# A change to a kernel

A Trainium2 kernel in Tile for eight cores. Each change is traced through the code before it is run; then its result is given, and at the end why.

## The inputs

From the reference program:

~~~python
kernel_name = 'mk_decoder_postln_d1_seqx_r4_8b5b1a'
~~~

The reference program's inputs, by name, type and shape, before any split over the cores:

~~~text
x: bfloat16 [16, 256, 256]
ctx_768: bfloat16 [16, 256, 192]
L0_attn_mu_k: bfloat16 [256]
L0_attn_mu_v: bfloat16 [256]
L0_attn_mu_r: bfloat16 [256]
L0_attn_Wk: bfloat16 [256, 256]
L0_attn_Wv: bfloat16 [256, 256]
L0_attn_Wr: bfloat16 [256, 256]
L0_attn_W_out: bfloat16 [256, 256]
L0_attn_w: bfloat16 [256]
L0_attn_u: bfloat16 [256]
L0_xattn_Wq: bfloat16 [256, 256]
L0_xattn_bq: bfloat16 [256]
L0_xattn_Wk: bfloat16 [192, 256]
L0_xattn_bk: bfloat16 [256]
L0_xattn_Wv: bfloat16 [192, 256]
L0_xattn_bv: bfloat16 [256]
L0_xattn_Wo: bfloat16 [256, 256]
L0_xattn_bo: bfloat16 [256]
L0_ffn_w_gate: bfloat16 [16, 256]
L0_ffn_w1_e: bfloat16 [16, 128, 256]
L0_ffn_w3_e: bfloat16 [16, 128, 256]
L0_ffn_w2_e: bfloat16 [16, 256, 128]
L0_ffn_w1_s: bfloat16 [256, 256]
L0_ffn_w3_s: bfloat16 [256, 256]
L0_ffn_w2_s: bfloat16 [256, 256]
~~~

## The kernel

This version passes the check below. Parts that the changes do not touch are left out, as marked.

~~~python
from contextlib import ExitStack
import concourse.bass as bass
import concourse.tile as tile
from concourse import mybir
from concourse.libnrt import PhysicalAddress, logical_to_physical_core_id
from concourse.masks import make_identity
BF = mybir.dt.bfloat16
F32 = mybir.dt.float32
ALU = mybir.AluOpType
ACTF = mybir.ActivationFunctionType
AX = mybir.AxisListType
CORES = ("core_a", "core_b", "hbm")
POOL, PE, ACT, DVE = (mybir.EngineType.Pool, mybir.EngineType.PE, mybir.EngineType.Activation, mybir.EngineType.DVE)
def input_shard_spec():
    return {
        "x": (None, CORES, None),
        "ctx_768": (CORES, None, None),
        "L0_ffn_w1_e": (CORES, None, None),
        "L0_ffn_w3_e": (CORES, None, None),
        "L0_ffn_w2_e": (CORES, None, None),
    }
def kernel(tc, ins, outs):
    nc = tc.nc
    out = outs[0]
    G = [list(range(8))]
    I = {k.replace("L0_", ""): v[tuple(slice(None) for _ in v.shape)] for k, v in ins.items()}
    with ExitStack() as es:
        con = es.enter_context(tc.sbuf_pool(name="con", bufs=1))
        wk = es.enter_context(tc.sbuf_pool(name="wk", bufs=2))
        nc.scalar.preload_act_table_set("natural_log_exp_and_others")
        vec = con.tile([16, 256], BF, name="vec")
        nc.vector.memset(vec[:], 0.0)
        ident = con.tile([128, 128], BF, name="ident")
        nc.vector.memset(ident[:], 1.0)
        kM = con.tile([128, 2, 8, 512], BF, name="kM")
        vaug = con.tile([128, 4, 16, 17], BF, name="vaug")
        low = con.tile([128, 4, 4], F32, name="low")
        upp = con.tile([128, 4, 4], F32, name="upp")
        with tc.manual_schedule(engines={POOL}):
            for m, n in enumerate(("attn_mu_k", "attn_mu_v", "attn_mu_r")):
                nc.gpsimd.dma_start(out=vec[m:m + 1, :], in_=I[n].unsqueeze(0))
            nc.gpsimd.affine_select(out=ident[:], in_=ident[:], pattern=[[-1, 128]], base=0, channel_multiplier=1,
                                    compare_op=ALU.is_equal, fill=0.0)
            nc.gpsimd.memset(vaug[:, :, :, 16:17], 1.0)
            nc.gpsimd.memset(low[:], 0.0)
            nc.gpsimd.memset(upp[:], 0.0)
            for i in range(4):
                if i > 0:
                    nc.gpsimd.memset(low[:, i, 0:i], 1.0)
                if i < 3:
                    nc.gpsimd.memset(upp[:, i, i + 1:4], 1.0)
            nc.gpsimd.memset(kM[:].rearrange("p c h k -> p (c h k)").bitcast(F32), 0.0)
        wz = con.tile([128, 512], BF, name="wz")
        nc.vector.memset(wz[:], 0.0)
        xin = con.tile([128, 4, 256], BF, name="xin")
        nc.sync.dma_start(out=xin[:], in_=I["x"].rearrange("t (b i) d -> (t b) i d", i=4))
        wa = con.tile([128, 4, 2, 256], BF, name="wa")
        for m, n in enumerate(("attn_Wk", "attn_Wv", "attn_Wr", "attn_W_out")):
            (nc.scalar, nc.sync)[m % 2].dma_start(out=wa[:, m], in_=I[n].rearrange("(o p) d -> p o d", p=128))
            if m == 1:
                nc.sync.dma_start(out=vec[3:4, :], in_=I["attn_w"].unsqueeze(0))
            if m == 2:
                nc.scalar.dma_start(out=vec[4:5, :], in_=I["attn_u"].unsqueeze(0))
        for m, n in enumerate(("xattn_bq", "xattn_bk", "xattn_bv", "xattn_bo")):
            nc.sync.dma_start(out=vec[5 + m:6 + m, :], in_=I[n].unsqueeze(0))
        ctx = con.tile([128, 4, 192], BF, name="ctx")
        nc.sync.dma_start(out=ctx[:], in_=I["ctx_768"].rearrange("b (k p) d -> p (b k) d", p=128))
        wkx = con.tile([128, 2, 256], BF, name="wkx")
        wvx = con.tile([128, 2, 256], BF, name="wvx")
        wqx = con.tile([128, 2, 256], BF, name="wqx")
        wox = con.tile([128, 2, 256], BF, name="wox")
        for t, n in ((wkx, "xattn_Wk"), (wvx, "xattn_Wv")):
            nc.sync.dma_start(out=t[:, 0], in_=I[n][0:128])
            nc.sync.dma_start(out=t[0:64, 1], in_=I[n][128:192])
        we1 = con.tile([128, 2, 256], BF, name="we1")
        we3 = con.tile([128, 2, 256], BF, name="we3")
        we2 = con.tile([128, 2, 2, 128], BF, name="we2")
        nc.sync.dma_start(out=we1[:], in_=I["ffn_w1_e"].rearrange("e f h -> f e h"))
        nc.sync.dma_start(out=we3[:], in_=I["ffn_w3_e"].rearrange("e f h -> f e h"))
        for e in range(2):
            nc.sync.dma_start(out=we2[:, e], in_=I["ffn_w2_e"][e].rearrange("(o p) f -> p o f", p=128))
        for t, n in ((wqx, "xattn_Wq"), (wox, "xattn_Wo")):
            nc.sync.dma_start(out=t[:], in_=I[n].rearrange("(c p) d -> p c d", p=128))
        wg = con.tile([16, 256], BF, name="wg")
        nc.sync.dma_start(out=wg[:], in_=I["ffn_w_gate"][:, :])
        wsh = con.tile([128, 3, 2, 256], BF, name="wsh")
        for m, n in enumerate(("ffn_w1_s", "ffn_w3_s", "ffn_w2_s")):
            nc.sync.dma_start(out=wsh[:, m], in_=I[n].rearrange("(o p) d -> p o d", p=128))
        mine = con.tile([128, 1536], BF, name="mine")
        wall = con.tile([128, 8, 1536], BF, name="wall")
        xs = con.tile([128, 2, 8, 2, 2, 16], BF, name="xs")
        xr = con.tile([128, 2, 8, 2, 2, 16], BF, name="xr")
        ysend = con.tile([128, 4, 256], BF, name="ysend")
        gat = con.tile([128, 4, 8, 256], BF, name="gat")
        xT = con.tile([128, 2, 32, 16], BF, name="xT")
        EK = con.tile([128, 2, 2, 2, 16, 17], BF, name="EK")
        nc.vector.memset(EK[:].rearrange("p h c k b t -> p (h c k b) t")[:, :, 0:1], 0.0)
        m01 = con.tile([128, 32, 17], BF, name="m01")
        nc.vector.memset(m01[:], 1.0)
        nc.vector.memset(m01[:, :, 0:1], 0.0)
        mhalf = con.tile([128, 1], F32, name="mhalf")
        nc.vector.memset(mhalf[:], -0.5)
        eb = con.tile([128, 16], F32, name="eb")
        nc.vector.memset(eb[:], 2.718281828459045)
        epsb = con.tile([128, 1], F32, name="epsb")
        nc.vector.memset(epsb[:], 1e-5)
        onec = con.tile([128, 1], BF, name="onec")
        nc.vector.memset(onec[:], 1.0)
        cc = es.enter_context(tc.collective(
            replica_groups=G, shared_outs=[wall[:], xr[:], gat[:]], sems=7))
        vT = con.tile([128, 2, 16], F32, name="vT")
        omu = con.tile([128, 2, 3], F32, name="omu")
        dec = con.tile([128, 2, 3], F32, name="dec")
        wT = con.tile([128, 3, 2, 256], BF, name="wT")
        w1 = con.tile([128, 3, 2, 256], BF, name="w1")
        w2 = con.tile([128, 3, 2, 256], BF, name="w2")
        wo = con.tile([128, 2, 256], BF, name="wo")
        amask = con.tile([128, 2, 544], F32, name="amask")
        S = con.tile([128, 2, 2, 544], F32, name="S")
        O = con.tile([128, 2, 2, 2, 256], BF, name="O")
        E = con.tile([128, 2, 512], F32, name="E")
        sgr = con.tile([128, 2, 512], BF, name="sgr")
        D = con.tile([128, 2, 512], F32, name="D")
        rd = con.tile([128, 2, 512], BF, name="rd")
        ns = con.tile([128, 2, 512], BF, name="ns")
        y = con.tile([128, 2, 2, 256], BF, name="y")
        ctxT = con.tile([128, 2, 512], BF, name="ctxT")
        wsT = con.tile([128, 3, 2, 256], BF, name="wsT")
        wgT = con.tile([128, 2, 16], BF, name="wgT")
        bvb = con.tile([128, 2], BF, name="bvb")
        boc = con.tile([128, 2], F32, name="boc")
        bqs = con.tile([128, 2], F32, name="bqs")
        kb = con.tile([128, 2, 512], BF, name="kb")
        def stat(p):
            mv = wk.tile([128, 2], F32, name="mv", tag="mv", bufs=6)
            st = wk.tile([128, 6], F32, name="st", tag="st", bufs=4)
            nc.vector.bn_stats(out=st[:], in_=p)
            nc.vector.bn_aggr(out=mv[:], in_=st[:])
            return mv
        def rstd(mv):
            rs = wk.tile([128, 1], F32, name="rs", tag="rs", bufs=6)
            nc.vector.tensor_scalar(out=rs[:], in0=mv[:, 1:2], scalar1=1e-5, scalar2=None, op0=ALU.add)
            nc.gpsimd.tensor_tensor(out=rs[:], in0=rs[:], in1=mhalf[:], op=ALU.pow)
            return rs
        def normalise(dst, p, mv, rs):
            nc.vector.tensor_scalar(out=dst, in0=p, scalar1=mv[:, 0:1], scalar2=rs[:], op0=ALU.subtract, op1=ALU.mult)
        es.enter_context(tc.manual_schedule(engines={PE}))
        with tc.psum_pool(name="psA", bufs=1) as ps, tc.manual_schedule(engines={ACT, DVE, POOL}):
            def trt(dt=BF):
                return ps.tile([128, 512 if dt == F32 else 1024], dt, name="tr", tag="tr", bufs=2)
            def mmt():
                return ps.tile([128, 512], F32, name="mm", tag="mm", bufs=6)
            def trm():
                return ps.tile([128, 1024], BF, name="trm", tag="mm", bufs=6)
# ... lines 155 to 163 left out
            def w_T(m):
                t = trm()
                for d in range(2):
                    for o in range(2):
                        nc.tensor.transpose(t[:, d * 256 + o * 128:d * 256 + (o + 1) * 128], wa[:, m, o, d * 128:(d + 1) * 128], ident[:])
                nc.scalar.copy(out=wT[:, m].rearrange("p d f -> p (d f)"), in_=t[:, 0:512])
            def w_out_T():
                t = trt()
                for d in range(2):
                    for o in range(2):
                        nc.tensor.transpose(t[:, d * 256 + o * 128:d * 256 + (o + 1) * 128], wa[:, 3, o, d * 128:(d + 1) * 128], ident[:])
                nc.scalar.copy(out=wo[:].rearrange("p c d -> p (c d)"), in_=t[:, 0:512])
            def ctx_T():
                for n, w in ((0, 128), (1, 64)):
                    t = trt()
                    for k in range(4):
                        nc.tensor.transpose(t[0:w, k * 128:(k + 1) * 128], ctx[:, k, n * 128:n * 128 + w], ident[:])
                    nc.scalar.copy(out=ctxT[0:w, n], in_=t[0:w, 0:512])
# ... lines 182 to 192 left out
            def mix(m):
                for d in range(2):
                    nc.vector.tensor_scalar(out=w1[:, m, d], in0=wT[:, m, d], scalar1=vT[:, d, m:m + 1], scalar2=None, op0=ALU.mult)
                    nc.vector.tensor_scalar(out=w2[:, m, d], in0=wT[:, m, d], scalar1=omu[:, d, m:m + 1], scalar2=None, op0=ALU.mult)
            def a_mask(c):
                nc.vector.tensor_scalar(out=amask[:, c], in0=m01[:].rearrange("p b t -> p (b t)"), scalar1=dec[:, c, 1:2], scalar2=None, op0=ALU.mult)
            pkvr = [[], []]
            def proj(h, m):
                p = mmt()
                pkvr[h].append(p)
                for c in range(2):
                    pc = p[:, c * 256:(c + 1) * 256].rearrange("p (b t) -> p b t", t=16)
                    for d, w in ((0, w1), (0, w2), (1, w2), (1, w1)):
                        prev = w is w2
                        nc.tensor.matmul(pc[:, :, 1:16] if prev else pc, lhsT=w[:, m, d, c * 128:(c + 1) * 128],
                                         rhs=xT[:, d, h * 16:(h + 1) * 16, 0:15 if prev else 16], start=d == 0 and not prev, stop=d == 1 and not prev)
            def exp_k(h):
                for c in range(2):
                    nc.scalar.activation(out=EK[:, h, c, 0, :, 1:17], in_=pkvr[h][0][:, c * 256:(c + 1) * 256].rearrange("p (b t) -> p b t", t=16), func=ACTF.Exp)
            def sig_r(h):
                nc.scalar.activation(out=E[:, h], in_=pkvr[h][2][:], func=ACTF.Exp, scale=-1.0)
                nc.scalar.activation(out=E[:, h], in_=E[:, h], func=ACTF.Ln, bias=1.0)
                nc.scalar.activation(out=sgr[:, h], in_=E[:, h], func=ACTF.Exp, scale=-1.0)
            def ekv(h, c):
                nc.vector.tensor_tensor(out=EK[:, h, c, 1, :, 1:17], in0=pkvr[h][1][:, c * 256:(c + 1) * 256].rearrange("p (b t) -> p b t", t=16),
                                        in1=EK[:, h, c, 0, :, 1:17], op=ALU.mult)
            def scan(h, c):
                nc.vector.tensor_tensor_scan(out=S[:, h, c], data0=amask[:, c], data1=EK[:, h, c].rearrange("p k b t -> p (k b t)"),
                                             initial=0.0, op0=ALU.mult, op1=ALU.add)
            def outs_(h, c):
                nc.vector.scalar_tensor_tensor(
                    out=O[:, h, c].rearrange("p k (b t) -> p (k b) t", t=16), in0=EK[:, h, c].rearrange("p k b t -> p (k b) t")[:, :, 1:17],
                    scalar=dec[:, c, 2:3], in1=S[:, h, c].rearrange("p (kb t) -> p kb t", t=17)[:, :, 0:16], op0=ALU.mult, op1=ALU.add)
            def ratio(h, c):
                f = slice(c * 256, (c + 1) * 256)
                nc.gpsimd.tensor_tensor(out=ns[:, h, f], in0=O[:, h, c, 1], in1=sgr[:, h, f], op=ALU.mult)
                nc.scalar.activation(out=D[:, h, f], in_=O[:, h, c, 0], func=ACTF.Ln)
                nc.scalar.activation(out=rd[:, h, f], in_=D[:, h, f], func=ACTF.Exp, scale=-1.0)
            def yy(h, c):
                f = slice(c * 256, (c + 1) * 256)
                nc.vector.tensor_tensor(out=y[:, h, c], in0=ns[:, h, f], in1=rd[:, h, f], op=ALU.mult)
            po = [[], []]
            ln1 = [[], []]
            x1 = con.tile([128, 2, 2, 256], BF, name="x1")
            def wout(h):
                for i in range(2):
                    p = mmt()
                    po[h].append(p)
                    q = p[:, 0:256]
                    for c in range(2):
                        nc.tensor.matmul(q, lhsT=y[:, h, c, i * 128:(i + 1) * 128], rhs=wo[:, c], start=c == 0, stop=False)
                    for c in range(2):
                        nc.tensor.matmul(q[:, c * 128:(c + 1) * 128], lhsT=xT[:, c, h * 16 + i * 8:h * 16 + i * 8 + 8].rearrange("p b t -> p (b t)"), rhs=ident[:], start=False, stop=c == 1)
            def ln1_stat(h):
                mv = wk.tile([128, 2, 2], F32, name="mv2", tag="mv2", bufs=2)
                rs = wk.tile([128, 2], F32, name="rs2", tag="rs2", bufs=2)
                sts = [wk.tile([128, 6], F32, name="st2", tag="st2", bufs=4) for _ in range(2)]
                for i in range(2):
                    nc.vector.bn_stats(out=sts[i][:], in_=po[h][i][:, 0:256])
                for i in range(2):
                    nc.vector.bn_aggr(out=mv[:, i], in_=sts[i][:])
                nc.scalar.activation(out=rs[:], in_=mv[:, :, 1], func=ACTF.Ln, bias=epsb[:])
                nc.scalar.activation(out=rs[:], in_=rs[:], func=ACTF.Exp, scale=-0.5)
                ln1[h] = (mv, rs)
            def ln1_norm(h):
                mv, rs = ln1[h]
                nb = wk.tile([128, 1], F32, name="nb", tag="nb", bufs=2)
                nc.vector.scalar_tensor_tensor(out=nb[:], in0=mv[:, 1, 0:1], scalar=-1.0, in1=rs[:, 1:2], op0=ALU.mult, op1=ALU.mult)
                nc.scalar.activation(out=x1[:, h, 1], in_=po[h][1][:, 0:256], func=ACTF.Identity, scale=rs[:, 1:2], bias=nb[:])
                nc.vector.tensor_scalar(out=x1[:, h, 0], in0=po[h][0][:, 0:256], scalar1=mv[:, 0, 0:1], scalar2=rs[:, 0:1], op0=ALU.subtract, op1=ALU.mult)
            def x1_send(h):
                ts = [trt(), trt()]
                for i in range(2):
                    for c in range(2):
                        nc.tensor.transpose(ts[i][:, c * 128:(c + 1) * 128], x1[:, h, i, c * 128:(c + 1) * 128], ident[:])
                for i in range(2):
                    eng = nc.scalar.copy if i else nc.vector.tensor_copy
                    eng(out=xs[:, h].rearrange("p s t c b -> p c (s t) b")[:, :, :, i * 8:(i + 1) * 8],
                        in_=ts[i][:, 0:256].rearrange("p (c b t) -> p c t b", c=2, t=16))
                cc.remote_dma_broadcast_einops(
                    xr[:, h].rearrange("p r t c b -> p r (t c b)"), xs[:, h].rearrange("p s t c b -> p s (t c b)"),
                    remote_sem=cc.sems[1 + h], rearrange="R p S f -> S p R f")
            def k_proj():
                for c in range(2):
                    p = trt(F32)
                    nc.tensor.matmul(p[:], lhsT=wkx[:, 0, c * 128:(c + 1) * 128], rhs=ctxT[:, 0], start=True, stop=False)
                    nc.tensor.matmul(p[:], lhsT=wkx[0:64, 1, c * 128:(c + 1) * 128], rhs=ctxT[0:64, 1], start=False, stop=True)
                    nc.scalar.activation(out=kb[:, c], in_=p[:], func=ACTF.Identity, bias=vT[:, c, 6:7])
                for hh in range(8):
                    nc.sync.dma_start(out=kM[16 * hh:16 * hh + 16, :, hh, :], in_=kb[16 * hh:16 * hh + 16])
            vps = {}
            def v_proj(k2):
                p = vps[k2] = mmt()
                for j in range(2):
                    k = k2 * 2 + j
                    nc.tensor.matmul(p[:, j * 256:(j + 1) * 256], lhsT=ctxT[:, 0, k * 128:(k + 1) * 128], rhs=wvx[:, 0], start=True, stop=False)
                    nc.tensor.matmul(p[:, j * 256:(j + 1) * 256], lhsT=ctxT[0:64, 1, k * 128:(k + 1) * 128], rhs=wvx[0:64, 1], start=False, stop=True)
            def v_out(k2):
                p = vps[k2]
                nc.scalar.copy(out=vaug[:, k2 * 2:k2 * 2 + 2, :, 0:16].rearrange("p k h d -> p (k h) d"), in_=p[:].rearrange("p (h d) -> p h d", d=16))
            def experts_T(e):
                t = trt()
                for k in range(2):
                    nc.tensor.transpose(t[:, k * 128:(k + 1) * 128], we1[:, e, k * 128:(k + 1) * 128], ident[:])
                    nc.tensor.transpose(t[:, 256 + k * 128:256 + (k + 1) * 128], we3[:, e, k * 128:(k + 1) * 128], ident[:])
                    nc.tensor.transpose(t[:, 512 + k * 128:512 + (k + 1) * 128], we2[:, e, k], ident[:])
                nc.scalar.copy(out=mine[:, e * 768:(e + 1) * 768], in_=t[:, 0:768])
            def bias_col():
                nc.vector.tensor_copy(out=bvb[:], in_=vT[:, :, 7])
                nc.vector.tensor_scalar(out=bqs[:], in0=vT[:, :, 5], scalar1=0.25, scalar2=None, op0=ALU.mult)
                p = trt(F32)
                for c in range(2):
                    for k in range(2):
                        nc.tensor.matmul(p[:, c:c + 1], lhsT=wox[:, k, c * 128:(c + 1) * 128], rhs=bvb[:, k:k + 1], start=k == 0, stop=k == 1)
                nc.vector.tensor_tensor(out=boc[:], in0=p[:, 0:2], in1=vT[:, :, 8], op=ALU.add)
            mix(0)
            proj(0, 0)
            exp_k(0)
# ... lines 311 to 313 left out
            mix(2)
            proj(0, 2)
            w_out_T()
            ekv(0, 0)
            scan(0, 0)
            proj(1, 0)
            sig_r(0)
# ... lines 321 to 363 left out
        qT = con.tile([128, 2, 2, 256], BF, name="qT")
        on = con.tile([128, 4, 256], BF, name="on")
        oT = con.tile([128, 4, 2, 128], BF, name="oT")
        x2 = con.tile([128, 4, 256], BF, name="x2")
        x2T = con.tile([128, 4, 2, 128], BF, name="x2T")
        xcp = con.tile([128, 2, 2, 256], BF, name="xcp")
        rec = con.tile([128, 4, 16], F32, name="rec")
        wB = con.tile([128, 4, 16, 128], BF, name="wB")
        ez = con.tile([128, 4, 16], F32, name="ez")
        comb = con.tile([128, 4, 16], BF, name="comb")
        o_ = out.rearrange("(r t) (h p) d -> t h p r d", t=2, p=128)
        with tc.psum_pool(name="psX", bufs=1, reuse_waits="tile") as ps:
            P = {"ps": ps}
            def bank2():
                return ps.tile([128, 2, 512], F32, name="b2", tag="b2", bufs=2)
            def bank1(tag="b1"):
                return P["ps"].tile([128, 512], F32, name=tag, tag=tag, bufs=2)
            def misc(dt=F32):
                return P["ps"].tile([128, 512 if dt == F32 else 1024], dt, name="misc", tag="misc", bufs=2)
            for c in range(2):
# ... lines 384 to 389 left out
                if c == 0:
                    nc.vector.tensor_scalar(out=q, in0=pq[:, 0], scalar1=0.25, scalar2=bqs[:, 0:1], op0=ALU.mult, op1=ALU.add)
                else:
                    nc.scalar.activation(out=q, in_=pq[:, 0], func=ACTF.Identity, scale=0.25, bias=bqs[:, 1:2])
            for b in range(2):
                for c in range(2):
                    nc.gpsimd.tensor_scalar(out=xcp[:, b, c, :].rearrange("p (r h q) -> p r h q", r=8, h=2),
                                            in0=xr[:, :, :, b, c, :].rearrange("p h r q -> p r h q"), scalar1=boc[:, c:c + 1], scalar2=None, op0=ALU.add)
            def shared_T(m):
                t = misc(BF)
                if m == 3:
                    for c in range(2):
                        nc.tensor.transpose(t[:, c * 16:(c + 1) * 16], wg[:, c * 128:(c + 1) * 128], ident[0:16, 0:16])
                    nc.vector.tensor_copy(out=wgT[:].rearrange("p c e -> p (c e)"), in_=t[:, 0:32])
                    return
                for k in range(2):
                    for o in range(2):
                        nc.tensor.transpose(t[:, k * 256 + o * 128:k * 256 + (o + 1) * 128], wsh[:, m, o, k * 128:(k + 1) * 128], ident[:])
                nc.vector.tensor_copy(out=wsT[:, m].rearrange("p k f -> p (k f)"), in_=t[:, 0:512])
            opt, ptt, accs = {}, {}, {}
            def scores(n):
                u, c, g = n // 4, n % 4 // 2, n % 2
                b, qt = u // 2, u % 2
                sc = bank2()
                for i in range(4):
                    for kt in range(2):
                        nc.tensor.matmul(sc[:, i // 2, (i % 2) * 256 + kt * 128:(i % 2) * 256 + (kt + 1) * 128],
                                         lhsT=kM[:, c, 4 * g + i, b * 256 + kt * 128:b * 256 + (kt + 1) * 128],
                                         rhs=qT[:, c, b, qt * 128:(qt + 1) * 128], start=True, stop=True)
                pt = wk.tile([128, 4, 2, 128], BF, name="pt", tag="pt", bufs=4)
                nc.scalar.activation(out=pt[:].rearrange("p i k q -> p (i k q)"), in_=sc[:].rearrange("p a q -> p (a q)"), func=ACTF.Exp)
                ptt[n] = pt
            def pv(n):
                u, c, g = n // 4, n % 4 // 2, n % 2
                if n % 4 == 0:
                    opt[u] = bank1()
                op = opt[u][:, 0:272].rearrange("p (h d) -> p h d", d=17)
                for i in range(4):
                    hh = c * 8 + 4 * g + i
                    for kt in range(2):
                        nc.tensor.matmul(op[:, hh, :], lhsT=ptt[n][:, i, kt, :], rhs=vaug[:, u // 2 * 2 + kt, hh, :], start=kt == 0, stop=kt == 1)
                if n % 4 == 3:
                    nc.vector.reciprocal(out=rec[:, u], in_=op[:, :, 16])
                    nc.vector.tensor_tensor(out=on[:, u].rearrange("p (h d) -> p h d", d=16), in0=op[:, :, 0:16],
                                            in1=rec[:, u].unsqueeze(2).to_broadcast([128, 16, 16]), op=ALU.mult)
            def post_a(u):
                t = misc(BF)
                for c in range(2):
                    nc.tensor.transpose(t[:, c * 128:(c + 1) * 128], on[:, u, c * 128:(c + 1) * 128], ident[:])
                (nc.scalar.copy if u == 3 else nc.vector.tensor_copy)(out=oT[:, u].rearrange("p c q -> p (c q)"), in_=t[:, 0:256])
            def post_b(u):
                b, qt = u // 2, u % 2
                p = misc()
                q = p[:, 0:256]
                for c in range(2):
                    nc.tensor.matmul(q, lhsT=oT[:, u, c], rhs=wox[:, c], start=c == 0, stop=False)
                for c in range(2):
                    nc.tensor.matmul(q[:, c * 128:(c + 1) * 128], lhsT=xcp[:, b, c, qt * 128:(qt + 1) * 128], rhs=ident[:], start=False, stop=c == 1)
                mv = stat(q)
                normalise(x2[:, u], q, mv, rstd(mv))
            def post_c(u):
                t = misc(BF)
                for c in range(2):
                    nc.tensor.transpose(t[:, c * 128:(c + 1) * 128], x2[:, u, c * 128:(c + 1) * 128], ident[:])
                (nc.scalar.copy if u >= 2 else nc.vector.tensor_copy)(out=x2T[:, u].rearrange("p c q -> p (c q)"), in_=t[:, 0:256])
            def gate_z(u, on_pool=False):
                z = misc()
                for c in range(2):
                    nc.tensor.matmul(z[:, 0:16], lhsT=x2T[:, u, c], rhs=wgT[:, c], start=c == 0, stop=c == 1)
                if u < 3 and not on_pool:
                    nc.scalar.activation(out=ez[:, u], in_=z[:, 0:16], func=ACTF.Exp, scale=-1.0)
                else:
                    nc.vector.tensor_scalar(out=ez[:, u], in0=z[:, 0:16], scalar1=-1.0, scalar2=None, op0=ALU.mult)
                    nc.gpsimd.tensor_tensor(out=ez[:, u], in0=eb[:], in1=ez[:, u], op=ALU.pow)
            def gate_a(u):
                def tmp(shape, name):
                    return wk.tile(shape, F32, name=name, tag=name, bufs=3)
                V = nc.vector
                s, hi, lo, h3, gs = tmp([128, 16], "s"), tmp([128, 4, 2], "hi"), tmp([128, 4, 2], "lo"), tmp([128, 4, 3], "h3"), tmp([128, 4], "gs")
                df, bt, rank, msd, rp = tmp([128, 4, 4], "df"), tmp([128, 4, 8], "bt"), tmp([128, 4], "rank"), tmp([128, 20], "msd"), tmp([128, 20], "rp")
                top, ws, sel = tmp([128, 8], "top"), tmp([128, 1], "ws"), tmp([128, 16], "sel")
                s4 = s[:].rearrange("p (g e) -> p g e", e=4)
                return [
                    lambda: V.memset(msd[:, 16:20], 2.0),
                    lambda: V.tensor_scalar(out=ez[:, u], in0=ez[:, u], scalar1=1.0, scalar2=None, op0=ALU.add),
                    lambda: V.reciprocal(out=s[:], in_=ez[:, u]),
                    lambda: V.tensor_tensor(out=hi[:], in0=s4[:, :, 0:2], in1=s4[:, :, 2:4], op=ALU.max),
                    lambda: V.tensor_tensor(out=lo[:], in0=s4[:, :, 0:2], in1=s4[:, :, 2:4], op=ALU.min),
                    lambda: V.tensor_tensor(out=h3[:, :, 2], in0=hi[:, :, 0], in1=hi[:, :, 1], op=ALU.add),
                    lambda: V.tensor_tensor(out=h3[:, :, 0:2], in0=hi[:], in1=lo[:], op=ALU.add),
                    lambda: V.tensor_reduce(out=gs[:], in_=h3[:], axis=AX.X, op=ALU.max),
                    lambda: V.tensor_tensor(out=df[:], in0=gs[:].unsqueeze(1).to_broadcast([128, 4, 4]), in1=gs[:].unsqueeze(2).to_broadcast([128, 4, 4]), op=ALU.subtract),
                    lambda: V.scalar_tensor_tensor(out=bt[:, :, 0:4], in0=df[:], scalar=0.0, in1=low[:], op0=ALU.is_ge, op1=ALU.mult),
                    lambda: V.scalar_tensor_tensor(out=bt[:, :, 4:8], in0=df[:], scalar=0.0, in1=upp[:], op0=ALU.is_gt, op1=ALU.mult),
                    lambda: V.tensor_reduce(out=rank[:], in_=bt[:], axis=AX.X, op=ALU.add),
                    lambda: V.scalar_tensor_tensor(out=msd[:, 0:16].rearrange("p (g e) -> p g e", e=4), in0=rank[:].unsqueeze(2).to_broadcast([128, 4, 4]),
                                                   scalar=1.5, in1=s4, op0=ALU.is_lt, op1=ALU.mult),
                    lambda: V.max(out=top[:], in_=msd[:]),
                    lambda: V.tensor_reduce(out=ws[:], in_=top[:, 4:8], axis=AX.X, op=ALU.add),
                    lambda: V.match_replace(out=rp[:], in_to_replace=top[:], in_values=msd[:], imm_value=-1.0),
                    lambda: V.tensor_scalar(out=ws[:], in0=ws[:], scalar1=1e-6, scalar2=None, op0=ALU.add),
                    lambda: V.scalar_tensor_tensor(out=sel[:], in0=rp[:, 0:16], scalar=0.0, in1=s[:], op0=ALU.is_lt, op1=ALU.mult),
                    lambda: V.reciprocal(out=ws[:], in_=ws[:]),
                    lambda: V.tensor_scalar(out=comb[:, u], in0=sel[:], scalar1=ws[:], scalar2=None, op0=ALU.mult),
                ]
            cTs = {}
            def gate_b(u, redo=False):
                t = misc(BF)
                nc.tensor.transpose(t[0:16, 0:128], comb[:, u], ident[:])
                cT = wk.tile([16, 128], BF, name="cT", tag="cT", bufs=2)
                nc.vector.tensor_copy(out=cT[:], in_=t[0:16, 0:128])
                cTs[u] = cT
                if u:
                    cD = nc.dram_tensor(f"cD{u}{redo}", [16, 128], BF)
                    nc.sync.dma_start(out=cD[:, :], in_=cT[:])
                    nc.sync.dma_start(out=wB[:, u], in_=cD[:, :].unsqueeze(0).to_broadcast([128, 16, 128]))
            def gate_c(u, q):
                p = misc()
                for i in range(4):
                    e = 4 * q + i
                    nc.tensor.matmul(p[:, i * 128:(i + 1) * 128], lhsT=ident[0:16, e:e + 1].to_broadcast([16, 128]), rhs=cTs[u][:], start=True, stop=True)
                nc.scalar.copy(out=wB[:, u, 4 * q:4 * q + 4].rearrange("p e q -> p (e q)"), in_=p[:])
            hs = {}
            def up(u, q):
                n = 2 if q < 0 else 4
                gu = [bank1("g"), bank1("u")]
                for m in range(2):
                    for i in range(n):
                        for k in range(2):
                            if q < 0:
                                l = wsT[:, m, k, i * 128:(i + 1) * 128]
                            else:
                                r, o = 2 * q + i // 2, i % 2 * 768 + m * 256 + k * 128
                                l = wall[:, r, o:o + 128]
                            nc.tensor.matmul(gu[m][:, i * 128:(i + 1) * 128], lhsT=l, rhs=x2T[:, u, k], start=k == 0, stop=k == 1)
                return gu
            def act(u, q, gu, h=None):
                w = 256 if q < 0 else 512
                sg = wk.tile([128, 512], BF, name="sg", tag="sg", bufs=3)
                nc.scalar.activation(out=sg[:, 0:w], in_=gu[0][:, 0:w], func=ACTF.Silu)
                if h is None:
                    h = hs[u, q] = wk.tile([128, 512], BF, name="h", tag="h", bufs=3)
                if q < 0:
                    nc.vector.tensor_tensor(out=h[:, 0:w], in0=gu[1][:, 0:w], in1=sg[:, 0:w], op=ALU.mult)
                    return
                uw = wk.tile([128, 512], BF, name="uw", tag="uw", bufs=3)
                nc.vector.tensor_tensor(out=uw[:], in0=gu[1][:], in1=wB[:, u, 4 * q:4 * q + 4].rearrange("p e q -> p (e q)"), op=ALU.mult)
                pop(2)
                nc.vector.tensor_tensor(out=h[:], in0=uw[:], in1=sg[:], op=ALU.mult)
            def down(u, q):
                if q < 0:
                    if u not in accs:
                        accs[u] = bank1()
                    nc.tensor.matmul(accs[u][:, 0:256], lhsT=ident[:], rhs=x2[:, u], start=True, stop=False)
                for i in range(2 if q < 0 else 4):
                    w2t = wsT[:, 2, i] if q < 0 else wall[:, 2 * q + i // 2, i % 2 * 768 + 512:i % 2 * 768 + 768]
                    nc.tensor.matmul(accs[u][:, 0:256], lhsT=hs[u, q][:, i * 128:(i + 1) * 128], rhs=w2t, start=False, stop=q == 3 and i == 3)
            def send(u):
                cc.remote_dma_broadcast_einops(gat[:, u], ysend[:, u], remote_sem=cc.sems[3 + u], repeat="R p f -> S p R f")
                cc.wait_inc(cc.sems[3 + u], 16, acquire=[gat[:, u]])
                if u < 3:
                    nc.sync.dma_start(out=o_[u // 2, u % 2], in_=gat[:, u])
                else:
                    for j in range(2):
                        (nc.sync, nc.scalar)[j].dma_start(out=o_[u // 2, u % 2, :, j * 4:(j + 1) * 4], in_=gat[:, u, j * 4:(j + 1) * 4])
            def finish(u):
                v = {}
                def a():
                    v["mv"] = mv = stat(accs[u][:, 0:256])
                    v["rs"] = rs = rstd(mv)
                    v["nb"] = nb = wk.tile([128, 1], F32, name="nb3", tag="nb3", bufs=2)
                    nc.gpsimd.tensor_tensor(out=nb[:], in0=mv[:, 0:1], in1=rs[:], op=ALU.mult)
                    nc.gpsimd.tensor_scalar(out=nb[:], in0=nb[:], scalar1=-1.0, scalar2=None, op0=ALU.mult)
                def b():
                    nc.scalar.activation(out=ysend[:, u], in_=accs[u][:, 0:256], func=ACTF.Identity, scale=v["rs"][:], bias=v["nb"][:])
                    send(u)
                def c():
                    normalise(ysend[:, u], accs[u][:, 0:256], v["mv"], v["rs"])
                    send(u)
                def a3():
                    v["mv"] = stat(accs[u][:, 0:256])
                    v["rs"] = rstd(v["mv"])
                return [a, b] if u < 3 else [a3, c]
            def true_max_attention():
                qf, kf = qT[:].rearrange("p c b q -> p (c b q)"), kM[:].rearrange("p c h k -> p (c h k)")
                vf, of = vaug[:].rearrange("p k h d -> p (k h d)"), on[:].rearrange("p u d -> p (u d)")
                ds = bass.ds
                kw = dict(hint_engines=())
                with tc.For_i(0, 2, **kw) as b, tc.For_i(0, 2, **kw) as qt, tc.For_i(0, 2, **kw) as c, tc.For_i(0, 8, **kw) as h:
                    qs = wk.tile([128, 128], BF, name="qs", tag="qs", bufs=1)
                    ks = wk.tile([128, 256], BF, name="ks", tag="ks", bufs=1)
                    vs = wk.tile([128, 2, 17], BF, name="vs", tag="vs", bufs=1)
                    nc.vector.tensor_copy(out=qs[:], in_=qf[:, ds(c * 512 + b * 256 + qt * 128, 128)])
                    nc.vector.tensor_copy(out=ks[:], in_=kf[:, ds(c * 4096 + h * 512 + b * 256, 256)])
                    for kt in range(2):
                        nc.vector.tensor_copy(out=vs[:, kt], in_=vf[:, ds(b * 544 + kt * 272 + c * 136 + h * 17, 17)])
                    p = misc()
                    nc.tensor.matmul(p[:, 0:256], lhsT=qs[:], rhs=ks[:], start=True, stop=True)
                    sb = wk.tile([128, 256], F32, name="sb", tag="sb", bufs=1)
                    nc.vector.tensor_scalar(out=sb[:], in0=p[:, 0:256], scalar1=1e4, scalar2=-1e4, op0=ALU.min, op1=ALU.max)
                    mx = wk.tile([128, 1], F32, name="mx", tag="mx", bufs=1)
                    nc.vector.tensor_reduce(out=mx[:], in_=sb[:], axis=AX.X, op=ALU.max)
                    nc.vector.tensor_scalar(out=sb[:], in0=sb[:], scalar1=mx[:], scalar2=None, op0=ALU.subtract)
                    pb = wk.tile([128, 256], BF, name="pb", tag="pb", bufs=1)
                    nc.scalar.activation(out=pb[:], in_=sb[:], func=ACTF.Exp)
                    t = misc(BF)
                    for kt in range(2):
                        nc.tensor.transpose(t[:, kt * 128:(kt + 1) * 128], pb[:, kt * 128:(kt + 1) * 128], ident[:])
                    pbT = wk.tile([128, 256], BF, name="pbT", tag="pbT", bufs=1)
                    nc.vector.tensor_copy(out=pbT[:], in_=t[:, 0:256])
                    o = misc()
                    for kt in range(2):
                        nc.tensor.matmul(o[:, 0:17], lhsT=pbT[:, kt * 128:(kt + 1) * 128], rhs=vs[:, kt], start=kt == 0, stop=kt == 1)
                    nc.vector.reciprocal(out=mx[:], in_=o[:, 16:17])
                    nc.vector.tensor_scalar(out=of[:, ds(b * 512 + qt * 256 + c * 128 + h * 16, 16)], in0=o[:, 0:16], scalar1=mx[:], scalar2=None, op0=ALU.mult)
            def redo():
                true_max_attention()
                for u in range(4):
                    post_a(u)
                    post_b(u)
                    if u < 3:
                        post_c(u)
                        gate_z(u, True)
                    if u < 2:
                        for g in gate_a(u):
                            g()
                        gate_b(u, True)
                for q in range(4):
                    gate_c(0, q)
                for u, q in ffn[0:3]:
                    act(u, q, up(u, q), hs[u, q])
            queue = []
            def pop(k):
                for _ in range(k):
                    if queue:
                        queue.pop(0)()
            def safe_count():
                ok = con.tile([128, 64], F32, name="ok")
                n = con.tile([128, 1], F32, name="nok")
                nb = con.tile([128, 1], BF, name="nokb")
                cnt = con.tile([1, 1], mybir.dt.int32, name="cnt")
                r = rec[:].rearrange("p u h -> p (u h)")
                nc.vector.tensor_scalar(out=ok[:], in0=r, scalar1=1e25, scalar2=None, op0=ALU.is_le)
                nc.vector.scalar_tensor_tensor(out=ok[:], in0=r, scalar=1e-30, in1=ok[:], op0=ALU.is_ge, op1=ALU.mult)
                nc.vector.tensor_reduce(out=n[:], in_=ok[:], axis=AX.X, op=ALU.add)
                nc.vector.tensor_copy(out=nb[:], in_=n[:])
                return nb, cnt
            def count(nb, cnt):
                p = misc()
                nc.tensor.matmul(p[0:1, 0:1], lhsT=nb[:], rhs=onec[:], start=True, stop=True)
                nc.vector.tensor_copy(out=cnt[:], in_=p[0:1, 0:1])
                return cnt
            side, side2 = {}, {}
            for f, at in ((post_a, (6, 10, 14)), (post_b, (7, 11, 15)), (post_c, (9, 13)), (gate_z, (10, 14))):
                for u, n in enumerate(at):
                    side.setdefault(n, []).append((f, u))
            for m in range(4):
                side.setdefault(m + 1, []).append((shared_T, m))
            for n, f, u in ((0, post_a, 3), (1, gate_b, 1), (1, post_b, 3), (3, post_c, 3), (4, gate_z, 3)):
                side2.setdefault(n, []).append((f, u))
            for n in range(18):
                if n < 16:
                    scores(n)
                if n > 1:
                    pv(n - 2)
                for f, u in side.get(n, []):
                    f(u)
                    if f is gate_z:
                        for g in gate_a(u):
                            g()
            ok = safe_count()
        with tc.psum_pool(name="psG", bufs=1, reuse_waits="tile") as ps:
            P["ps"] = ps
            cc.wait_inc(cc.sems[0], 16, acquire=[wall[:]])
            ffn = [(0, -1), (1, -1)] + [(u, q) for u in range(2) for q in range(4)]
            ffn += [(2, -1), (3, -1)] + [(u, q) for u in range(2, 4) for q in range(4)]
            ready = []
            with tc.manual_schedule(engines={DVE}):
                gu0 = up(0, -1)
                gate_b(0)
                gu1 = up(1, -1)
                for q in range(4):
                    gate_c(0, q)
                act(0, -1, gu0)
                post_a(3)
                act(1, -1, gu1)
                post_c(2)
                gate_b(1)
                post_b(3)
                cnt = count(*ok)
                gate_z(2, True)
                act(0, 0, up(0, 0))
                rv = nc.values_load(cnt[:], engines=[PE, ACT, DVE, POOL, mybir.EngineType.SP], min_val=0, max_val=8192)
                with tc.If(rv != 8191, preferred_fallthrough_block=False):
                    redo()
                queue += gate_a(2) + [lambda: ready.append(2)]
                down(0, -1)
                down(1, -1)
                for n in range(3, len(ffn) + 1):
                    if n < len(ffn):
                        act(*ffn[n], up(*ffn[n]))
                    down(*ffn[n - 1])
                    if ffn[n - 1][1] == 3:
                        queue[0:0] = finish(ffn[n - 1][0])
                    if n == 3:
                        post_c(3)
                    if n == 4:
                        gate_z(3)
                    if n == 6:
                        queue += gate_a(3) + [lambda: ready.append(3)]
                    if ready:
                        gate_b(ready.pop())
                    pop(3 if n < len(ffn) else 9)
~~~

## The check

Each version is built for the chip and then run in the instruction-level simulator with its race detector on. The run must end, and the outputs must be finite and agree with the reference within bounds. A version can fail by a data race, a semaphore race, a deadlock, NaN or inf, wrong values, a read of memory that it has not written, or a refusal by the build. The simulator fills memory that was never written with NaN and refuses most reads of bytes that still belong to an earlier tile. Tile gives a tile its slot at its first write; tiles of one tag take their slots in the order in which the code first writes them, while other ready work may be reordered; a deadlock over slots is found when the kernel is built.

## Change 1, to the kernel above

~~~diff
--- before.py
+++ after.py
@@ -50,6 +50,8 @@
                 if i < 3:
                     nc.gpsimd.memset(upp[:, i, i + 1:4], 1.0)
             nc.gpsimd.memset(kM[:].rearrange("p c h k -> p (c h k)").bitcast(F32), 0.0)
+        vec2 = con.tile([16, 256], BF, name="vec2")
+        nc.vector.memset(vec2[:], 0.0)
         wz = con.tile([128, 512], BF, name="wz")
         nc.vector.memset(wz[:], 0.0)
         xin = con.tile([128, 4, 256], BF, name="xin")
@@ -62,7 +64,7 @@
             if m == 2:
                 nc.scalar.dma_start(out=vec[4:5, :], in_=I["attn_u"].unsqueeze(0))
         for m, n in enumerate(("xattn_bq", "xattn_bk", "xattn_bv", "xattn_bo")):
-            nc.sync.dma_start(out=vec[5 + m:6 + m, :], in_=I[n].unsqueeze(0))
+            nc.sync.dma_start(out=vec2[m:m + 1, :], in_=I[n].unsqueeze(0))
         ctx = con.tile([128, 4, 192], BF, name="ctx")
         nc.sync.dma_start(out=ctx[:], in_=I["ctx_768"].rearrange("b (k p) d -> p (b k) d", p=128))
         wkx = con.tile([128, 2, 256], BF, name="wkx")
@@ -109,6 +111,7 @@
         cc = es.enter_context(tc.collective(
             replica_groups=G, shared_outs=[wall[:], xr[:], gat[:]], sems=7))
         vT = con.tile([128, 2, 16], F32, name="vT")
+        vT2 = con.tile([128, 2, 16], F32, name="vT2")
         omu = con.tile([128, 2, 3], F32, name="omu")
         dec = con.tile([128, 2, 3], F32, name="dec")
         wT = con.tile([128, 3, 2, 256], BF, name="wT")
@@ -277,7 +280,7 @@
                     p = trt(F32)
                     nc.tensor.matmul(p[:], lhsT=wkx[:, 0, c * 128:(c + 1) * 128], rhs=ctxT[:, 0], start=True, stop=False)
                     nc.tensor.matmul(p[:], lhsT=wkx[0:64, 1, c * 128:(c + 1) * 128], rhs=ctxT[0:64, 1], start=False, stop=True)
-                    nc.scalar.activation(out=kb[:, c], in_=p[:], func=ACTF.Identity, bias=vT[:, c, 6:7])
+                    nc.scalar.activation(out=kb[:, c], in_=p[:], func=ACTF.Identity, bias=vT2[:, c, 1:2])
                 for hh in range(8):
                     nc.sync.dma_start(out=kM[16 * hh:16 * hh + 16, :, hh, :], in_=kb[16 * hh:16 * hh + 16])
             vps = {}
@@ -298,13 +301,13 @@
                     nc.tensor.transpose(t[:, 512 + k * 128:512 + (k + 1) * 128], we2[:, e, k], ident[:])
                 nc.scalar.copy(out=mine[:, e * 768:(e + 1) * 768], in_=t[:, 0:768])
             def bias_col():
-                nc.vector.tensor_copy(out=bvb[:], in_=vT[:, :, 7])
-                nc.vector.tensor_scalar(out=bqs[:], in0=vT[:, :, 5], scalar1=0.25, scalar2=None, op0=ALU.mult)
+                nc.vector.tensor_copy(out=bvb[:], in_=vT2[:, :, 2])
+                nc.vector.tensor_scalar(out=bqs[:], in0=vT2[:, :, 0], scalar1=0.25, scalar2=None, op0=ALU.mult)
                 p = trt(F32)
                 for c in range(2):
                     for k in range(2):
                         nc.tensor.matmul(p[:, c:c + 1], lhsT=wox[:, k, c * 128:(c + 1) * 128], rhs=bvb[:, k:k + 1], start=k == 0, stop=k == 1)
-                nc.vector.tensor_tensor(out=boc[:], in0=p[:, 0:2], in1=vT[:, :, 8], op=ALU.add)
+                nc.vector.tensor_tensor(out=boc[:], in0=p[:, 0:2], in1=vT2[:, :, 3], op=ALU.add)
             mix(0)
             proj(0, 0)
             exp_k(0)
@@ -314,6 +317,10 @@
             mix(2)
             proj(0, 2)
             w_out_T()
+            t = trt()
+            for c in range(2):
+                nc.tensor.transpose(t[:, c * 16:(c + 1) * 16], vec2[:, c * 128:(c + 1) * 128], ident[0:16, 0:16])
+            nc.scalar.copy(out=vT2[:].rearrange("p c v -> p (c v)"), in_=t[:, 0:32])
             ekv(0, 0)
             scan(0, 0)
             proj(1, 0)
@@ -371,6 +378,10 @@
         wB = con.tile([128, 4, 16, 128], BF, name="wB")
         ez = con.tile([128, 4, 16], F32, name="ez")
         comb = con.tile([128, 4, 16], BF, name="comb")
+        okm = con.tile([128, 64], F32, name="okm")
+        okn = con.tile([128, 1], F32, name="okn")
+        okb = con.tile([128, 1], BF, name="okb")
+        cnt = con.tile([1, 1], mybir.dt.int32, name="cnt")
         o_ = out.rearrange("(r t) (h p) d -> t h p r d", t=2, p=128)
         with tc.psum_pool(name="psX", bufs=1, reuse_waits="tile") as ps:
             P = {"ps": ps}
@@ -437,6 +448,11 @@
                 for c in range(2):
                     nc.tensor.transpose(t[:, c * 128:(c + 1) * 128], on[:, u, c * 128:(c + 1) * 128], ident[:])
                 (nc.scalar.copy if u == 3 else nc.vector.tensor_copy)(out=oT[:, u].rearrange("p c q -> p (c q)"), in_=t[:, 0:256])
+            def shift(mv, rs):
+                nb = wk.tile([128, 1], F32, name="nb3", tag="nb3", bufs=2)
+                nc.gpsimd.tensor_tensor(out=nb[:], in0=mv[:, 0:1], in1=rs[:], op=ALU.mult)
+                nc.gpsimd.tensor_scalar(out=nb[:], in0=nb[:], scalar1=-1.0, scalar2=None, op0=ALU.mult)
+                return nb
             def post_b(u):
                 b, qt = u // 2, u % 2
                 p = misc()
@@ -446,7 +462,11 @@
                 for c in range(2):
                     nc.tensor.matmul(q[:, c * 128:(c + 1) * 128], lhsT=xcp[:, b, c, qt * 128:(qt + 1) * 128], rhs=ident[:], start=False, stop=c == 1)
                 mv = stat(q)
-                normalise(x2[:, u], q, mv, rstd(mv))
+                rs = rstd(mv)
+                if u < 3:
+                    normalise(x2[:, u], q, mv, rs)
+                else:
+                    nc.scalar.activation(out=x2[:, u], in_=q, func=ACTF.Identity, scale=rs[:], bias=shift(mv, rs)[:])
             def post_c(u):
                 t = misc(BF)
                 for c in range(2):
@@ -456,7 +476,7 @@
                 z = misc()
                 for c in range(2):
                     nc.tensor.matmul(z[:, 0:16], lhsT=x2T[:, u, c], rhs=wgT[:, c], start=c == 0, stop=c == 1)
-                if u < 3 and not on_pool:
+                if u < 2 and not on_pool:
                     nc.scalar.activation(out=ez[:, u], in_=z[:, 0:16], func=ACTF.Exp, scale=-1.0)
                 else:
                     nc.vector.tensor_scalar(out=ez[:, u], in0=z[:, 0:16], scalar1=-1.0, scalar2=None, op0=ALU.mult)
@@ -504,7 +524,7 @@
                     nc.sync.dma_start(out=cD[:, :], in_=cT[:])
                     nc.sync.dma_start(out=wB[:, u], in_=cD[:, :].unsqueeze(0).to_broadcast([128, 16, 128]))
             def gate_c(u, q):
-                p = misc()
+                p = misc() if q < 2 else bank1()
                 for i in range(4):
                     e = 4 * q + i
                     nc.tensor.matmul(p[:, i * 128:(i + 1) * 128], lhsT=ident[0:16, e:e + 1].to_broadcast([16, 128]), rhs=cTs[u][:], start=True, stop=True)
@@ -557,9 +577,7 @@
                 def a():
                     v["mv"] = mv = stat(accs[u][:, 0:256])
                     v["rs"] = rs = rstd(mv)
-                    v["nb"] = nb = wk.tile([128, 1], F32, name="nb3", tag="nb3", bufs=2)
-                    nc.gpsimd.tensor_tensor(out=nb[:], in0=mv[:, 0:1], in1=rs[:], op=ALU.mult)
-                    nc.gpsimd.tensor_scalar(out=nb[:], in0=nb[:], scalar1=-1.0, scalar2=None, op0=ALU.mult)
+                    v["nb"] = shift(mv, rs)
                 def b():
                     nc.scalar.activation(out=ysend[:, u], in_=accs[u][:, 0:256], func=ACTF.Identity, scale=v["rs"][:], bias=v["nb"][:])
                     send(u)
@@ -604,13 +622,12 @@
                     nc.vector.tensor_scalar(out=of[:, ds(b * 512 + qt * 256 + c * 128 + h * 16, 16)], in0=o[:, 0:16], scalar1=mx[:], scalar2=None, op0=ALU.mult)
             def redo():
                 true_max_attention()
-                for u in range(4):
+                for u in range(3):
                     post_a(u)
                     post_b(u)
-                    if u < 3:
+                    if u < 2:
                         post_c(u)
                         gate_z(u, True)
-                    if u < 2:
                         for g in gate_a(u):
                             g()
                         gate_b(u, True)
@@ -624,21 +641,17 @@
                     if queue:
                         queue.pop(0)()
             def safe_count():
-                ok = con.tile([128, 64], F32, name="ok")
-                n = con.tile([128, 1], F32, name="nok")
-                nb = con.tile([128, 1], BF, name="nokb")
-                cnt = con.tile([1, 1], mybir.dt.int32, name="cnt")
                 r = rec[:].rearrange("p u h -> p (u h)")
-                nc.vector.tensor_scalar(out=ok[:], in0=r, scalar1=1e25, scalar2=None, op0=ALU.is_le)
-                nc.vector.scalar_tensor_tensor(out=ok[:], in0=r, scalar=1e-30, in1=ok[:], op0=ALU.is_ge, op1=ALU.mult)
-                nc.vector.tensor_reduce(out=n[:], in_=ok[:], axis=AX.X, op=ALU.add)
-                nc.vector.tensor_copy(out=nb[:], in_=n[:])
-                return nb, cnt
-            def count(nb, cnt):
+                return [
+                    lambda: nc.vector.tensor_scalar(out=okm[:], in0=r, scalar1=1e25, scalar2=None, op0=ALU.is_le),
+                    lambda: nc.vector.scalar_tensor_tensor(out=okm[:], in0=r, scalar=1e-30, in1=okm[:], op0=ALU.is_ge, op1=ALU.mult),
+                    lambda: nc.vector.tensor_reduce(out=okn[:], in_=okm[:], axis=AX.X, op=ALU.add),
+                    lambda: nc.vector.tensor_copy(out=okb[:], in_=okn[:]),
+                ]
+            def count():
                 p = misc()
-                nc.tensor.matmul(p[0:1, 0:1], lhsT=nb[:], rhs=onec[:], start=True, stop=True)
+                nc.tensor.matmul(p[0:1, 0:1], lhsT=okb[:], rhs=onec[:], start=True, stop=True)
                 nc.vector.tensor_copy(out=cnt[:], in_=p[0:1, 0:1])
-                return cnt
             side, side2 = {}, {}
             for f, at in ((post_a, (6, 10, 14)), (post_b, (7, 11, 15)), (post_c, (9, 13)), (gate_z, (10, 14))):
                 for u, n in enumerate(at):
@@ -652,12 +665,13 @@
                     scores(n)
                 if n > 1:
                     pv(n - 2)
+                if n == 17:
+                    gate_b(0)
                 for f, u in side.get(n, []):
                     f(u)
-                    if f is gate_z:
+                    if f is gate_z and u == 0:
                         for g in gate_a(u):
                             g()
-            ok = safe_count()
         with tc.psum_pool(name="psG", bufs=1, reuse_waits="tile") as ps:
             P["ps"] = ps
             cc.wait_inc(cc.sems[0], 16, acquire=[wall[:]])
@@ -666,37 +680,36 @@
             ready = []
             with tc.manual_schedule(engines={DVE}):
                 gu0 = up(0, -1)
-                gate_b(0)
                 gu1 = up(1, -1)
+                for a, b in zip(gate_a(1), safe_count() + [lambda: None] * 99):
+                    queue += [a, b]
+                pop(12)
+                act(0, -1, gu0)
+                pop(12)
+                act(1, -1, gu1)
                 for q in range(4):
                     gate_c(0, q)
-                act(0, -1, gu0)
-                post_a(3)
-                act(1, -1, gu1)
-                post_c(2)
+                count()
+                pop(99)
+                act(0, 0, up(0, 0))
                 gate_b(1)
-                post_b(3)
-                cnt = count(*ok)
-                gate_z(2, True)
-                act(0, 0, up(0, 0))
                 rv = nc.values_load(cnt[:], engines=[PE, ACT, DVE, POOL, mybir.EngineType.SP], min_val=0, max_val=8192)
                 with tc.If(rv != 8191, preferred_fallthrough_block=False):
                     redo()
-                queue += gate_a(2) + [lambda: ready.append(2)]
                 down(0, -1)
                 down(1, -1)
+                late = {3: [(post_a, 3), (post_c, 2)], 4: [(post_b, 3), (gate_z, 2)], 6: [(post_c, 3)], 7: [(gate_z, 3)]}
                 for n in range(3, len(ffn) + 1):
                     if n < len(ffn):
                         act(*ffn[n], up(*ffn[n]))
                     down(*ffn[n - 1])
                     if ffn[n - 1][1] == 3:
                         queue[0:0] = finish(ffn[n - 1][0])
-                    if n == 3:
-                        post_c(3)
-                    if n == 4:
-                        gate_z(3)
-                    if n == 6:
-                        queue += gate_a(3) + [lambda: ready.append(3)]
+                    for f, u in late.get(n, []):
+                        f(u)
+                    if n in (6, 10):
+                        u = 2 if n == 6 else 3
+                        queue += gate_a(u) + [lambda u=u: ready.append(u)]
                     if ready:
                         gate_b(ready.pop())
                     pop(3 if n < len(ffn) else 9)
~~~

### Trace

1. The diff in order, effects only.
 - `vec2` [16,256] BF is added: a DVE memset, then four sync DMAs into rows 0 to 3 in place of `vec` rows 5 to 8.
 - `vT2` [128,2,16] F32 is added. `k_proj` reads column 1 and `bias_col` columns 2, 0 and 3, in place of `vT` 6, 7, 5 and 8.
 - After `w_out_T()`, a `trt()` tile takes two transposes of `vec2`, and ACT copies it to `vT2`.
 - `okm`, `okn`, `okb` and `cnt` become `con` tiles made earlier.
 - `shift(mv, rs)` uses tag `nb3` (2 slots). `post_b(3)` normalises on ACT. `finish` calls `shift`.
 - `gate_z` takes the Pool path from u = 2.
 - `gate_c` takes `bank1()` for q of 2 and 3.
 - `redo` runs `post_a`/`post_b` for u 0 to 2 and the rest for u 0 and 1.
 - `safe_count` becomes a list of four lambdas; `count()` uses the `con` tiles.
 - `gate_b(0)` moves to n = 17 in `psX`. `gate_a(1)` moves to the `psG` queue.
 - `post_a(3)`, `post_c(2)`, `post_b(3)`, `gate_z(2)`, `post_c(3)` and `gate_z(3)` go into `late`. `gate_a(2)` is queued at n = 6 and `gate_a(3)` at n = 10.

2. `vec2`: are all bytes that the transposes read written? The memset covers all 16 rows and the DMAs replace rows 0 to 3. Each transpose takes [16,128] with `ident[0:16, 0:16]` and writes 16 columns; c = 0, 1 fill columns 0 to 31, and `in_=t[:, 0:32]` fills all 32 columns of `vT2`. Columns 0 to 3 are bq, bk, bv, bo, which match the readers' 0, 1, 2, 3. The calls of `k_proj()` and `bias_col()` are in left-out lines, so their position is not settled here; the printed mapping is right.

3. PSUM in `psG`: tags `misc`, `b1`, `g`, `u` hold 2 banks each, 8 in all. Can the `b1` tiles of `gate_c` block `accs`? Before the `If`, `gate_c(0,2)` and `gate_c(0,3)` take both slots, each released by its `nc.scalar.copy`. In `redo` the same happens. `down(0,-1)` and `down(1,-1)` take `accs[0]` and `accs[1]` only after that. `accs[2]` comes at n = 11, after `finish(0)` is popped at n = 6. No cycle shows.

4. The queue before the `If`. `gate_a(1)` has 20 entries, and zip gives 40. The first `pop(12)` runs six gate entries and six from the second list, whose first four are all of `safe_count`. So `okb` is written by `lambda: nc.vector.tensor_copy(out=okb[:], in_=okn[:])` before `count()` issues its matmul, and DVE's order has it ahead of the `cnt` copy. `act(0,-1)` and `act(1,-1)` return before their `pop(2)`. `pop(99)` empties the list, so `comb[:, 1]` exists when `gate_b(1)` is reached.

5. `gate_b(0)` in `psX`: `comb[:, 0]` was written by `gate_a(0)` at n = 10. Its `cT` is the first of two slots, read by `gate_c(0, q)`; `gate_b(1)` takes the second. The `redo` tiles come third and fourth, after those reads in the code. This closes.

6. `rv != 8191`: `rec` has 128 × 64 = 8192 entries, so a healthy count is 8192 and the branch is taken. The new `redo` rewrites `x2` for u 0 to 2, `x2T` for u 0 and 1, and the first three `h` tiles. `post_a(3)`, `post_b(3)` and `post_c(2)` now follow the `If` and read the rewritten `on` and `x2`. Values stay right on either path.

7. `post_b(3)`: `scale=rs[:], bias=shift(mv, rs)[:]` gives q·rs − mean·rs, the same normalisation. ACT reads PSUM, and the two Pool operations touch only SBUF, which the Trainium skill's PSUM page requires of Pool. `nb3` has two slots; this use is at n = 4 and `finish(0)` follows at n = 6. It closes.

8. `x2T` timing: `up(2,-1)` is at n = 10 and `post_c(2)` at n = 3; `up(3,-1)` is at n = 11 and `post_c(3)` at n = 6. Both are written first. `gate_z(2)` at n = 4 precedes `gate_a(2)`, and `gate_z(3)` at n = 7 precedes `gate_a(3)`.

9. Is `wB[:, 2]` written before `act(2, 0)` reads it? The list `ffn` has (0,−1), (1,−1) at 0, 1; (0,q) at 2 to 5; (1,q) at 6 to 9; (2,−1), (3,−1) at 10, 11; (2,q) at 12 to 15; (3,q) at 16 to 19. `gate_a` counts: memset, ez, s, hi, lo, two h3, gs, df, two bt, rank, msd, top, ws, rp, ws add, sel, ws reciprocal, comb: 20. With `ready.append(2)` that is 21.
 - n = 6: `finish(0)` puts a, b in front and the 21 follow. `pop(3)` runs a, b and one; 20 remain.
 - n = 7, 8, 9: each `act` pops 2 and the end pops 3; 15, 10, 5 remain.
 - n = 10: `act(2,-1)` returns early, popping nothing. `finish(1)` goes in front; `pop(3)` takes a, b and one; 4 remain, with the 21 of `gate_a(3)` behind them.
 - n = 11: `act(3,-1)` pops nothing; `pop(3)` leaves one, which is `ready.append(2)`.
 - n = 12: `act(2, 0)` issues `in1=wB[:, u, 4 * q:4 * q + 4]` with u = 2, q = 0. Only then does `pop(2)` append 2 to `ready`, and `gate_b(2)` comes after `down(3,-1)`.
 So the only write, `nc.sync.dma_start(out=wB[:, u], ...)` for u = 2, is traced after the read.

10. Does another line fill `wB[:, 2]`? `gate_c` is called with u = 0 only, `gate_b(0)` writes no `wB`, and `gate_b(1)` and `redo` write u of 0 and 1. `wB` has no memset. Could scheduling rescue it? Dependencies follow the order of the code, so the later DMA waits for the read, and DVE is under `manual_schedule`. In the earlier code the 21 entries were queued before n = 3: 5 + 5 + 5 by n = 5, 2 + 1 at n = 6, and the rest at n = 7, with `gate_b(2)` at n = 8, ahead of 12. The move to n = 6 removed that margin.

11. u = 3 for completeness: at n = 12, `pop(2)` takes one entry of `gate_a(3)` and `pop(3)` three, so 17 of 21 remain; then 12, 7, 2 after n = 13, 14, 15. `act(3, 0)` at n = 16 reads `wB[:, 3]` before its `pop(2)` runs `comb` and `ready.append(3)`. The same fault recurs.

12. Weighing: the fault in step 9 is fixed by the trace-time list and occurs on every schedule and both sides of the `If`. No build-time cycle or semaphore fault was found in the printed lines. `wB` belongs to `con`, one buffer never recycled, so the bytes were never written and hold NaN, which `uw` would carry into `h`, `accs[2]` and the output. The cause met first is the read of unwritten `wB[:, 2, 0:4]`; NaN is its consequence and the alternative label. The forecast is a failure by reading unwritten memory.

Verdict before the run: it reads memory that it has not written, or goes out of bounds (chance of passing: 3 in 100).

### Result

The version read memory that it had not written, or went out of bounds.

~~~text
concourse.bass_interp.WorkerFailure: Worker process crashed during simulation: 1 (exit code 1), 2 (exit code 1), 3 (exit code 1), 4 (exit code 1), 5 (exit code 1), 6 (exit code 1), 7 (exit code 1), 8 (exit code 1)
Worker 1 raised RuntimeError: Attempt to read data for sbuf tensor wB_527 (id: 81) accessed memory that's uninitialized
(The other workers' errors are in this exception's `raised`, and on stderr.)
~~~

## Trying a fix

Steps 9 and 10 found this fault: the uninitialized `wB_527` of worker 1's message is `wB`, first read unwritten by `act(2, 0)` at n = 12. Step 11's repeat for u = 3 shares the late queueing, but its extra entries come only from that delay.

~~~diff
--- before.py
+++ after.py
@@ -708,6 +708,6 @@
                     for f, u in late.get(n, []):
                         f(u)
-                    if n in (6, 10):
-                        u = 2 if n == 6 else 3
+                    if n in (4, 10):
+                        u = 2 if n == 4 else 3
                         queue += gate_a(u) + [lambda u=u: ready.append(u)]
                     if ready:
~~~

With `gate_z(2)` traced first at n = 4, the 21 entries leave 18, 13, 10, 5, 0 after n = 4 to 8, and `gate_b(2)` comes at n = 9. From n = 10 the u = 3 list leaves 20, 17, 12, 7, 2; the first `pop(2)` of n = 15 empties it, so `gate_b(3)` precedes n = 16. That margin is narrow but fixed. A fault in left-out lines or later slot use could still show; neither is expected. Chance of passing: 89 in 100.

The patched version passed the check.

The pass confirms that the order of trace-time pops was the fault. It says nothing of a chip, where the patched version was not run. The patch cures the fault: `gate_b(2)` is issued at n = 9 and `gate_b(3)` at n = 15. It gives up two trips of the delay of `gate_a(2)`. The list for u = 3 empties one trip before its reader; since `gate_z(3)` stands at n = 7, it could also be queued earlier.

## Why change 1 failed

A read needs an earlier write in program order, because dependencies follow the code as traced; no schedule can put a later write in front. Before the change, queueing ahead of n = 3 put `gate_b(2)` at n = 8, four trips before its reader. A chip would be harmed (not run): the gate weights would be leftover bytes.

The trace in hindsight. Step 9 decided it, and its recount holds. Step 10's earlier-code count also holds: `ready.append(2)` runs at the end of n = 7 and `gate_b(2)` at n = 8.

Step 11's second fault, `wB[:, 3]`, is real; the patched version does not have it, since the four entries left at n = 10 are gone. Step 2 left the `k_proj()` and `bias_col()` positions to left-out lines; the patched version keeps those `vec2` lines, so its pass settles that doubt for the simulator.

To carry over. When work drained from a trace-time queue is moved later, recount the pops trip by trip, including early returns and entries put in front, and check that the producer is issued, in the order of the code as traced, before the first read of its output.
